# A change to a kernel

A Trainium2 kernel in raw Bass. Each change is traced through the code before it is run; then its result is given, and at the end why.

## The inputs

The reference program's inputs, by name, type and shape:

~~~text
x: float32 [8, 100, 256]
ctx_2048: float32 [8, 1444, 256]
mask_1xSxS2_ff0: float32 [1, 100, 1444]
g_xattn: float32 [2]
g_ffn: float32 [2]
L0_xattn_Wq: float32 [256, 2048]
L0_xattn_bq: float32 [2048]
L0_xattn_Wk: float32 [256, 512]
L0_xattn_bk: float32 [512]
L0_xattn_Wv: float32 [256, 512]
L0_xattn_bv: float32 [512]
L0_xattn_Wo: float32 [2048, 256]
L0_xattn_qn_w: float32 [128]
L0_xattn_kn_w: float32 [128]
L0_ffn_gate_weight: float32 [8, 256]
L0_ffn_wi: float32 [8, 256, 1024]
L0_ffn_wo: float32 [8, 1024, 256]
L1_xattn_Wq: float32 [256, 256]
L1_xattn_bq: float32 [256]
L1_xattn_Wkv: float32 [256, 512]
L1_xattn_bkv: float32 [512]
L1_xattn_Wp: float32 [256, 256]
L1_xattn_bp: float32 [256]
L1_ffn_Wr: float32 [8, 256]
L1_ffn_Wg: float32 [8, 176, 256]
L1_ffn_Wu: float32 [8, 176, 256]
L1_ffn_Wd: float32 [8, 256, 176]
L1_ffn_Wsg: float32 [352, 256]
L1_ffn_Wsu: float32 [352, 256]
L1_ffn_Wsd: float32 [256, 352]
~~~

## The kernel

This version passes the check below. Parts that the changes do not touch are left out, as marked.

~~~python
from contextlib import ExitStack
import itertools
import numpy as np
import concourse.bass as bass
from concourse import mybir
F32 = mybir.dt.float32
BF16 = mybir.dt.bfloat16
I16 = mybir.dt.int16
I32 = mybir.dt.int32
ALU = mybir.AluOpType
ACT = mybir.ActivationFunctionType
AX = mybir.AxisListType
P = 128
BANK = 512
B = 8
S = 100
T = B * S
NT = -(-T // P)
TR = T - (NT - 1) * P
SE = 1444
D = 256
DC = D // P
# ... lines 23 to 25 left out
ROUND = 12582912.0
class Space:
    def __init__(self, nc, ctx, stage):
        self.nc, self.ctx, self.stage, self.sems = nc, ctx, stage, []
        ctx.callback(self.release)
    def release(self):
        if self.sems:
            self.nc.clear_and_free_semaphores(self.sems)
            self.nc.all_engine_barrier()
    def sb(self, name, shape, dt=F32):
        return self.ctx.enter_context(self.nc.sbuf_tensor(f"{self.stage}_{name}", shape, dt))
    def ps(self, name, shape, dt=F32):
        return self.ctx.enter_context(self.nc.psum_tensor(f"{self.stage}_{name}", shape, dt))
    def sem(self, name):
        self.sems.append(self.nc.alloc_semaphore(f"{self.stage}_{name}"))
        return self.sems[-1]
class Chain:
    def __init__(self, eng, sem, base=0):
        self.eng, self.sem, self.base, self.n = eng, sem, base, 0
    def __call__(self, ins):
        self.n += 1
        ins.then_inc(self.sem, 1)
        self.eng.wait_ge(self.sem, self.base + self.n)
# ... lines 49 to 56 left out
        sp = Space(nc, ctx, "const")
        zeroed, made = sp.sem("zeroed"), sp.sem("made")
        block = ctx.enter_context(nc.Block())
        @block.gpsimd
        def _(pool):
            pool.memset(ident[:, :], 0.0).then_inc(zeroed, 1)
            pool.wait_ge(zeroed, 1)
            pool.affine_select(out=ident[:, :], in_=ident[:, :], compare_op=ALU.not_equal, fill=1.0, base=0,
                               pattern=[[-1, P]], channel_multiplier=1).then_inc(made, 1)
            pool.memset(ones[:, :], 1.0).then_inc(made, 1)
def layer_norm(nc, stage, ident, xres, xnT, xrow=None, x_src=None, g_src=None, gates=None, add_src=None, gate=None):
# ... lines 68 to 70 left out
        sp = Space(nc, ctx, stage)
        y = xrow if xrow is not None else sp.sb("y", [P, NT, D])
        junk = sp.sb("junk", [P, 2, D])
        add = sp.sb("add", [P, NT, D]) if add_src is not None else None
# ... lines 75 to 78 left out
        (g_in, cleared, summed, dve_own, mean_done, squared, var_done, sqrted, normed, turned, evac) = (sp.sem(n) for n in names)
        x_in = [sp.sem(f"x_in{i}") for i in range(3)]
        block = ctx.enter_context(nc.Block())
# ... lines 82 to 143 left out
        def _(pe):
            for j, (h, c) in enumerate(TURNS):
                for n in range(*HALVES[h]):
                    rows = P if n < NT - 1 else TR
                    at = (n - 4 * h) * P
                    if c == 0:
                        pe.wait_ge(normed, n + 1)
                    mm = pe.transpose(xt[j][:, at:at + rows], y[0:rows, n, c * P:(c + 1) * P],
                                      ident[0:rows, 0:rows])
                mm.then_inc(turned, 1)
NH, NKV, HD = 16, 4, 128
KC = -(-SE // P)
KR = SE - (KC - 1) * P
SOFT = float(HD) ** -0.5
def attention0(nc, ident, ones, xnT, ctxT, maskT, Wq, bq, Wk, bkT, Wv, bvT, Wo, qn_w, kn_w, out):
# ... lines 159 to 166 left out
    ORDER = (1, 2, 0)
    rows_of = lambda c: P if c < KC - 1 else KR
    rows_in = lambda n: P if n < NT - 1 else TR
    with ExitStack() as ctx:
        sp = Space(nc, ctx, "a0")
# ... lines 172 to 180 left out
        cx = sp.sb("cx", [P, 2, DC, SE])
# ... lines 182 to 191 left out
        wq = big[:, 0:4096].rearrange("p (c n) -> p c n", c=DC)
# ... lines 193 to 195 left out
        qst = sp.sb("qst", [P, 3, NH])
# ... lines 197 to 206 left out
        psum = sp.ps("banks", [P, 8, BANK])
        bank = [psum[:, i, :] for i in range(8)]
# ... lines 209 to 220 left out
        block = ctx.enter_context(nc.Block())
# ... lines 222 to 407 left out
        def _(dve):
# ... lines 409 to 481 left out
            def subtract(s):
# ... lines 483 to 527 left out
        def _(act):
# ... lines 529 to 570 left out
            def deviations(s):
# ... lines 572 to 575 left out
                act.activation(ksd[0:KR, KC - 1:KC], MB[0:KR, KC - 1:KC], ACT.Sqrt, bias=eps[0:KR, :],
                               scale=1.0 / HD).then_inc(k_sd, 1)
# ... lines 578 to 632 left out
def moe0(nc, ident, ones, xres, gate_col, xnT, xrow, gateT, wi, wo):
    HC = I0 // P
    W4 = 4 * CAP
    NS = 4
    with ExitStack() as ctx:
        sp = Space(nc, ctx, "m0")
        gw = sp.sb("gw", [P, DC, E0])
        before = sp.sb("before", [P, P])
# ... lines 641 to 652 left out
        psum = sp.ps("banks", [P, 8, BANK])
        bank = [psum[:, i, :] for i in range(8)]
# ... lines 655 to 660 left out
        w_in = [sp.sem(f"w_in{j}") for j in range(NS)]
        block = ctx.enter_context(nc.Block())
# ... lines 663 to 665 left out
        def _(pool):
            pool.memset(before[:, :], 1.0).then_inc(pool_own, 1)
            pool.iota(slot_no[:, :], [[1, CAP]], 0, 0, allow_small_or_imprecise_dtypes=True).then_inc(set_up, 1)
            pool.iota(index_weight[:, :, :], [[0, NT], [-1, E0]], E0, 0,
                      allow_small_or_imprecise_dtypes=True).then_inc(set_up, 1)
            pool.memset(gate[:, 0], 0.0).then_inc(set_up, 1)
            pool.wait_ge(pool_own, 1)
            pool.affine_select(out=before[:, :], in_=before[:, :], compare_op=ALU.is_gt, fill=0.0, base=0,
                               pattern=[[1, P]], channel_multiplier=-1).then_inc(set_up, 1)
        @block.sync
        def _(sync):
            sync.dma_start(gw[:, :, :], gateT.rearrange("(c p) e -> p c e", p=P)).then_inc(loaded, 16)
            for i in range(0, E0 // NS):
                for j in range(NS):
                    sync.wait_ge(e_ready, NS * i + j + 1)
                    sync.dma_start(wi_t[:, j, :, :],
                                   wi[NS * i + j].rearrange("(c p) n -> p c n", p=P)).then_inc(w_in[j], 16)
                    sync.dma_start(wo_t[:, j, :, :],
                                   wo[NS * i + j].rearrange("(c p) n -> p c n", p=P)).then_inc(w_in[j], 16)
        @block.vector
        def _(dve):
# ... lines 687 to 733 left out
        def _(act):
# ... lines 735 to 745 left out
        def _(pe):
# ... lines 747 to 813 left out
NROUT = E1 * F1 // P
NCH1 = -(-(E1 * F1 + FS1) // P)
TH = T // 2
def moe1(nc, ident, xres, gate_col, xnT, WrT, Wgu, Wd, out):
    ORDER = list(range(NROUT, NCH1)) + list(range(NROUT))
# ... lines 819 to 823 left out
    rows_of = lambda n: P if n < NT - 1 else TR
    with ExitStack() as ctx:
        sp = Space(nc, ctx, "m1")
# ... lines 827 to 841 left out
        psum = sp.ps("banks", [P, 8, BANK])
        bank = [psum[:, i, :] for i in range(8)]
# ... lines 844 to 850 left out
        block = ctx.enter_context(nc.Block())
        @block.gpsimd
        def _(pool):
# ... lines 854 to 869 left out
        def _(sync):
            sync.dma_start(gw[:, :, :], WrT.rearrange("(c p) e -> p c e", p=P)).then_inc(loaded, 16)
            for c in ORDER:
                sync.dma_start(wgu[:, c], Wgu[c]).then_inc(wgu_in[c], 16)
            sync.dma_start(wd[:, :, :], Wd.rearrange("c p d -> p c d")).then_inc(wd_in, 16)
            for n in range(NT):
                sync.wait_ge(o_done, n + 1)
                sync.dma_start(out[n * P:n * P + rows_of(n), :], res[0:rows_of(n), n, :]).then_inc(stored, 16)
            sync.wait_ge(stored, 16 * NT)
        @block.scalar
        def _(act):
# ... lines 881 to 894 left out
        def _(dve):
# ... lines 896 to 907 left out
            for i, (c, half) in enumerate(STEPS):
                to = gu[:, c, half * TH:(half + 1) * TH]
# ... lines 910 to 923 left out
        def _(pe):
# ... lines 925 to 967 left out
H1, HD1 = 16, 16
F16 = mybir.dt.float16
U8 = mybir.dt.uint8
NR = 4
RK = B * SE // NR
CH = 2 * -(-RK // (2 * P))
CR = (RK - (CH - 2) * P) // 2
# ... lines 975 to 1035 stand in the diff
                if r:
                    sync.wait_ge(cx_used, NM * (r - 1) + m + 1)
                at = m * BANK
# ... lines 1039 to 1151 stand in the diff
            mm.then_inc(vt_ready, 1)
            pe.wait_ge(vd_done, 1)
            for k in range(DC):
                mm = pe.matmul(xps[:, 1, k * P:(k + 1) * P], ones[:, :], vdiag[:, k, :], start=True, stop=True)
# ... lines 1156 to 1187 stand in the diff
                act.copy(vint[:, j % 2].rearrange("p h c d -> p c h d"),
                         vi[:, j % 2].rearrange("p c (h d) -> p c h d", h=H1)).then_inc(v_done, 1)
        @block.vector
        def _(dve):
            own = Chain(dve, own_)
# ... lines 1193 to 1226 stand in the diff
                    dve.wait_ge(split, t - 1)
                dve.tensor_tensor(by_head(kh), by_head(kq), scale(1), ALU.mult).then_inc(khat_done, 1)
                if t and t % 3 == 0:
                    magnitudes(t - 1)
            magnitudes(NU - 1)
# ... lines 1232 to 1349 stand in the diff
    UW = (3 * BANK, RK - 3 * BANK)
    UAT = (0, 3 * BANK)
    NU = 2 * NR
    VLAG = 2 * NU + 2
# ... lines 1354 to 1368 left out
    with ExitStack() as ctx:
        sp = Space(nc, ctx, "a1")
        kb = sp.sb("kb", [P, 2, RK], F16)
        vb = sp.sb("vb", [P, 2, NR * CH, HD1], BF16)
        qb = sp.sb("qb", [P, 2, NR, T], F16)
# ... lines 1374 to 1383 stand in the diff
        pt = sp.sb("pt", [P, NR, NB, 2, P], BF16)
        mx = sp.sb("mx", [P, 2, NU])
        nb = sp.sb("nb", [P, 2])
        sums = sp.sb("sums", [P, 3, QT1, NR])
        osc = sp.sb("osc", [P, 2, QT1])
        ao = sp.sb("ao", [P, NT, C])
        wp = sp.sb("wp", [P, DC, D])
        aoT = sc[:, 0, 0:DC * T].rearrange("p (c t) -> p c t", c=DC)
# ... lines 1392 to 1403 stand in the diff
        pt_in = [sp.sem(f"pt_in{g}") for g in range(NR)]
        block = ctx.enter_context(nc.Block())
        rng = lambda g: slice(32 * g, 32 * g + 32)
        def from_one(eng, sem, value):
            if value > 0:
                eng.wait_ge(sem, value)
        @block.sync
# ... lines 1411 to 1417 stand in the diff
                    sync.dma_start(qb[rng(g), par, g, :], q_dram[h]).then_inc(kv_in[par], 16)
                sync.dma_start(vb[:, par].rearrange("p c d -> p (c d)"),
                               v_dram[h].rearrange("p c d -> p (c d)")).then_inc(kv_in[par], 16)
# ... lines 1421 to 1427 stand in the diff
                    sync.wait_ge(pv_done, NR * left_at[lt - 1] + g + 1)
                sync.dma_start(vl[:, :, g * CH:(g + 1) * CH, :].rearrange("p h c d -> p h (c d)"),
                               v_dram[4 * lt:4 * lt + 4, :, g * CH:(g + 1) * CH, :].rearrange("h p c d -> p h (c d)")
                               ).then_inc(vl_in, 16)
            def turn(t, g):
                wait_apart(sync, exp_done, NR * t + g + 1, passed)
                if t:
                    wait_apart(sync, conv_done, NR * (t - 1) + g + 1, passed)
                sync.dma_start_transpose(pp[:, g], pi[:, g, :].bitcast(I16)).then_inc(pt_in[g], 16)
            left_loads = {}
            for lt in range(NLEFT):
                begin = left_at[lt - 1] + 4 if lt else 2
# ... lines 1440 to 1452 stand in the diff
            sync.wait_ge(set_up, 1)
            for t in range(NTILE):
                for g in range(NR):
                    turn(t, g)
                kind, h, qt = order[t]
                if kind == "main" and qt == 1 and h + 1 < H1:
                    if t >= 2:
                        wait_apart(sync, pv_done, NR * (t - 1), passed)
                    head(h + 1)
                if t in left_loads:
                    load, lt, g = left_loads[t]
                    load(lt, g)
        @block.gpsimd
        def _(pool):
            pool.memset(qb[:, 1], 0.0).then_inc(q_cleared[1], 1)
            pool.memset(pi[:, :, RK:], 0).then_inc(set_up, 1)
            for t in range(NTILE):
                for g in range(NR):
                    wait_apart(pool, pt_in[g], 16 * (t + 1), passed)
                    if t:
                        wait_apart(pool, pv_done, NR * (t - 1) + g + 1, passed)
                    pool.tensor_scalar(pt[:, g], pp[:, g].bitcast(U8).rearrange("p b (q s) -> p b s q", s=2),
                                       1.0, 0.0, ALU.mult, ALU.add).then_inc(conv_done, 1)
        @block.scalar
        def _(act):
            for t in range(NTILE):
                j = group_at[t]
                act.wait_ge(bias_done, t + 1)
                if j >= 3:
                    act.wait_ge(o_own, 2 * j - 5)
                for g in range(NR):
                    if t:
                        wait_apart(act, pt_in[g], 16 * t, passed)
                    act.activation(pi[:, g, 0:RK], sc[:, (NR * t + g) % NPAIR, :], ACT.Exp,
                                   bias=nb[:, t % 2:t % 2 + 1], scale=1.0,
                                   accum_out=sums[:, j % 3, order[t][2], g:g + 1]).then_inc(exp_done, 1)
# ... lines 1489 to 1497 stand in the diff
            def bias(t):
                dve.wait_ge(max_found, t + 1)
                if t >= 2:
                    dve.wait_ge(exp_done, NR * (t - 1))
                dve.tensor_scalar(nb[:, t % 2:t % 2 + 1], top[:, t % 2:t % 2 + 1], -1.0, LN255,
                                  ALU.mult, ALU.add).then_inc(bias_done, 1)
            def sum_up(j):
                dve.tensor_reduce(osc[:, 0, 0:groups[j][3]], sums[:, j % 3, 0:groups[j][3], :], AX.X, ALU.add).then_inc(o_own, 1)
# ... lines 1506 to 1508 left out
            def outputs(j):
                kind, h, first, count = groups[j]
# ... lines 1511 to 1565 left out
        def _(pe):
# ... lines 1567 to 1596 left out
            def weigh(what, tile, u):
                values, to = what
# ... lines 1599 to 1650 left out
                                   start=(c == 0), stop=(c == DC - 1))
                mm.then_inc(res_ready, 1)
def build_program(nc, a, out):
    def dram(name, shape, dt=F32):
# ... lines 1655 to 1664 stand in the diff
        constants(nc, ident, ones)
        xres, gates = sp.sb("xres", [P, NT, D]), sp.sb("gates", [P, 4])
        g_src = [a[n][0:1, i:i + 1] for i in range(2) for n in ("g_xattn", "g_ffn")]
        layer_norm(nc, "ln0", ident, xres, xnT, x_src=a["x"], g_src=g_src, gates=gates)
        attention0(nc, ident, ones, xnT, a["ctxT"], a["maskT"], a["Wq0"], a["bq0"], a["Wk0"], a["bk0T"], a["Wv0"],
                   a["bv0T"], a["Wo0"], a["qn_w"], a["kn_w"], add0.rearrange("(b s) d -> b s d", b=B))
        with nc.sbuf_tensor("all_xrow", [P, NT, D], F32) as xrow:
# ... lines 1672 to 1680 stand in the diff
    row = lambda v: v.reshape(1, -1)
    col = lambda v: v.reshape(-1, 1)
    pad = np.zeros((NCH1 * P - E1 * F1 - FS1, D), np.float32)
    rows = lambda routed, shared: np.concatenate([routed.reshape(E1 * F1, D), shared, pad]).reshape(NCH1, P, D)
# ... lines 1685 to 1711 left out
~~~

## The check

Each version is built for the chip and then run in the instruction-level simulator with its race detector on. The run must end, and the outputs must be finite and agree with the reference within bounds. A version can fail by a data race, a semaphore race, a deadlock, NaN or inf, wrong values, a read of memory that it has not written, or a refusal by the build. The simulator fills memory that was never written with NaN and refuses most reads of bytes that still belong to an earlier tile.

## Change 1, to the kernel above

~~~diff
--- before.py
+++ after.py
@@ -975,61 +975,78 @@
 NM = -(-RK // BANK)
 LW = RK - (NM - 1) * BANK
 LN255 = float(np.log(255.0))
+QSCALE = float(HD1) ** -0.5
 QT1 = T // P
 NMAIN = H1 * QT1
 NLEFT = H1 // 4
 NTILE = NMAIN + NLEFT
-def kv1(nc, ident, ones, ctxT, Wkv, bkv, k_dram, v_dram, sv_dram):
+def kvq1(nc, ident, ones, xres, gate_col, bp, xnT, Wq, bq, ctxT, Wkv, bkv, sq, svc, q_dram, k_dram, v_dram):
     NPAIR = CH // 2
     NU = NR * NPAIR
     assert NPAIR == 2 * NM
     rows_in = lambda t: P if t % NPAIR < NPAIR - 1 else CR
-    def keys_of(u, c):
-        at = 2 * u * P
-        return slice(at + c * P, at + (c + 1) * P) if u < NPAIR - 1 else slice(at + c, RK, 2)
+    keys_in = lambda t: (2, P) if t % NPAIR < NPAIR - 1 else (1, 2 * CR)
+    def key_block(u, c):
+        at = 2 * u * P + c * P
+        return slice(at, min(at + P, RK))
+    def value_block(u, c):
+        return slice(2 * u * P + c, min(2 * (u + 1) * P, RK), 2)
     C = H1 * HD1
-    NPIECE, ON_POOL = 8, (6, 7)
+    NPIECE = 8
     PC = NR * CH // NPIECE
-    ORDER = (0, 1, 6, 2, 3, 4, 7, 5)
+    NS = 4
     with ExitStack() as ctx:
         sp = Space(nc, ctx, "kv")
         w = sp.sb("w", [P, DC, 2 * C])
         bias = sp.sb("bias", [P, 2 * C])
-        brest = sp.sb("brest", [P, 2, C])
-        bsplit = sp.sb("bsplit", [P, C], BF16)
+        brest = sp.sb("brest", [P, 2, 2 * C])
+        bsplit = sp.sb("bsplit", [P, 2 * C], BF16)
+        wq = sp.sb("wq", [P, DC, C])
+        qbias = sp.sb("qbias", [P, C])
+        bpb = sp.sb("bpb", [P, D])
         ones16 = sp.sb("ones16", [P, P], BF16)
         cx = sp.sb("ctx", [P, DC, RK])
         vrow = sp.sb("vrow", [P, NR * CH, C])
-        vraw = sp.sb("vraw", [P, 2, 2, C])
         vi = sp.sb("vi", [P, 2, PC, C], I16)
-        vint = sp.sb("vint", [P, 4, H1, PC, HD1], BF16)
+        vint = sp.sb("vint", [P, 2, H1, PC, HD1], BF16)
         ki = sp.sb("ki", [P, 2, 2 * C], I16)
         kst = sp.sb("kst", [P, 2, 3, 2 * H1])
         khat = sp.sb("khat", [P, 2, 2 * C])
-        ksplit = sp.sb("ksplit", [P, 2, 2, H1, 2, HD1], F16)
-        kT = sp.sb("kT", [P, 2, 4, BANK], F16)
+        ksplit = sp.sb("ksplit", [P, NS, 4, 2, 4, 2, HD1], F16)
+        kT = sp.sb("kT", [P, NS, 4, 2 * P], F16)
         vabs = sp.sb("vabs", [P, 2, C])
-        vcol = sp.sb("vcol", [P, DC, 3])
+        vcol = sp.sb("vcol", [P, DC, 2])
+        later = vrow[:, 3 * CH:4 * CH, :].rearrange("p c n -> p (c n)")
+        q = later[:, 0:NT * C].rearrange("p (n c) -> p n c", n=NT)
+        qst = later[:, 1792:1792 + 3 * NT * H1].rearrange("p (i n h) -> p i n h", i=3, n=NT)
+        qi = later[:, 2200:2200 + NT * C // 2].bitcast(I16).rearrange("p (n c) -> p n c", n=NT)
+        qrep = later[:, 3100:3100 + NT * C].bitcast(F16).rearrange("p (n h s d) -> p n h s d", n=NT, h=H1, s=2)
+        qT = sp.sb("qT", [P, NT, 4, P], F16)
         vdiag = sp.sb("vdiag", [P, DC, P])
         vsc = sp.sb("vsc", [P, C])
-        id16 = sp.sb("id16", [P, P], F16)
-        kps = sp.ps("kp", [P, 2, 2, C])
-        vps = sp.ps("vp", [P, 2, 2, C])
-        tps = sp.ps("tp", [P, 2, 2, 4, P], F16)
+        kps = sp.ps("kp", [P, 3, 2, C])
+        vps = sp.ps("vp", [P, 3, 2, C])
         xps = sp.ps("xp", [P, 2, BANK])
-        names = ("w_in", "cx_used", "k_ready", "v_ready", "k_read", "v_evac", "v_added", "own", "khat_done",
-                 "hi_done", "split", "turned", "t_evac", "vm_ready", "vt_ready", "vd_done", "vs_ready", "vsc_done", "stored",
-                 "id_done", "v_cleared", "b_split", "vi_done", "vp_done", "vp_round", "v_done", "sv_done", "passed")
-        (w_in, cx_used, k_ready, v_ready, k_read, v_evac, v_added, own_, khat_done,
-         hi_done, split, turned, t_evac, vm_ready, vt_ready, vd_done, vs_ready, vsc_done, stored,
-         id_done, v_cleared, b_split, vi_done, vp_done, vp_round, v_done, sv_done, passed) = (sp.sem(n) for n in names)
+        names = ("w_in", "cx_used", "k_ready", "v_ready", "k_read", "v_evac", "own", "khat_done",
+                 "hi_done", "split", "vm_ready", "vt_ready", "vd_done", "vs_ready", "vsc_done",
+                 "v_cleared", "b_split", "vi_done", "v_done",
+                 "wq_in", "bp_in", "bp_own", "q_cleared", "q_ready", "q_evac", "q_scaled", "q_int", "q_rep", "q_turned", "q_stored")
+        (w_in, cx_used, k_ready, v_ready, k_read, v_evac, own_, khat_done,
+         hi_done, split, vm_ready, vt_ready, vd_done, vs_ready, vsc_done,
+         v_cleared, b_split, vi_done, v_done,
+         wq_in, bp_in, bp_own, q_cleared, q_ready, q_evac, q_scaled, q_int, q_rep, q_turned, q_stored) = (sp.sem(n) for n in names)
         cx_in = [sp.sem(f"cx_in{m}") for m in range(NM)]
-        stored_k = [sp.sem(f"stored_k{i}") for i in range(2)]
+        turned = [sp.sem(f"turned{i}") for i in range(NS)]
+        stored_k = [sp.sem(f"stored_k{i}") for i in range(NS)]
         stored_v = [sp.sem(f"stored_v{i}") for i in range(2)]
         block = ctx.enter_context(nc.Block())
         width = [BANK] * (NM - 1) + [LW]
+        q_rows = lambda n: P if n < NT - 1 else TR
+        q_out = [kps[:, n // 2, n % 2, :] for n in range(NT - 1)] + [vps[:, 0, 0, :]]
         @block.sync
         def _(sync):
+            sync.dma_start(wq[:, :, :], Wq.rearrange("(c p) n -> p c n", p=P)).then_inc(wq_in, 16)
+            sync.dma_start(qbias[:, :], bq.to_broadcast([P, C])).then_inc(wq_in, 16)
             sync.dma_start(bias[:, :], bkv.to_broadcast([P, 2 * C])).then_inc(w_in, 16)
             sync.dma_start(w[:, :, :], Wkv.rearrange("(c p) n -> p c n", p=P)).then_inc(w_in, 16)
             def load(r, m):
@@ -1039,113 +1056,118 @@
                 sync.dma_start(cx[:, :, at:at + width[m]],
                                ctxT[:, :, r * RK + at:r * RK + at + width[m]].rearrange("c p n -> p c n")
                                ).then_inc(cx_in[m], 16)
-            def store(r, m):
-                sync.wait_ge(t_evac, NPAIR * r + 2 * (m + 1))
+            def turn(t):
+                sync.wait_ge(split, t + 1)
+                if t >= NS:
+                    sync.wait_ge(stored_k[t % NS], 16 * (t // NS))
+                sync.dma_start_transpose(kT[:, t % NS].rearrange("p q (c n) -> p (q c) n", c=2),
+                                         ksplit[:, t % NS].rearrange("p q c h s d -> p (q c h s d)")
+                                         ).then_inc(turned[t % NS], 16)
+            def store(t):
+                r, u = divmod(t, NPAIR)
+                count, n = keys_in(t)
+                sync.wait_ge(turned[t % NS], 16 * (t // NS + 1))
+                sync.dma_start(k_dram[:, r, :, 2 * u * P:2 * u * P + count * n].rearrange("q p n -> p q n"),
+                               kT[:, t % NS, :, 0:count * n]).then_inc(stored_k[t % NS], 16)
+            def queries():
+                sync.wait_ge(q_scaled, 1)
                 for i in range(4):
-                    dst = k_dram.rearrange("(q i) (g r) n -> i g r q n", i=4, g=NR)
-                    dst = dst[i, r, :, :, m * BANK:m * BANK + width[m]]
-                    sync.dma_start(dst, kT[32 * i:32 * i + 32, m % 2, :, 0:width[m]]).then_inc(stored_k[m % 2], 16)
+                    sync.dma_start(sq[32 * i:32 * i + 32, NMAIN:NTILE],
+                                   qst[0:TR, 1, NT - 1, :].rearrange("t (l i) -> t i l", i=4)[:, i],
+                                   allow_slow_non_contiguous=True).then_inc(q_stored, 16)
+                sync.wait_ge(q_rep, NT)
+                sync.dma_start_transpose(qT[:, :, :, :].rearrange("p n q t -> p (n q) t"),
+                                         qrep.rearrange("p n h s d -> p (n h s d)")).then_inc(q_turned, 16)
+                sync.wait_ge(q_turned, 16)
+                for q4 in range(4):
+                    to = q_dram[4 * q4:4 * q4 + 4].rearrange("h p t -> (h p) t")
+                    sync.dma_start(to[:, 0:(NT - 1) * P].rearrange("p (n t) -> p n t", t=P), qT[:, 0:NT - 1, q4, :]
+                                   ).then_inc(q_stored, 16)
+                    sync.dma_start(to[:, (NT - 1) * P:T], qT[:, NT - 1, q4, 0:TR]).then_inc(q_stored, 16)
             for m in range(NM):
                 load(0, m)
-            for r in range(0, NR - 1):
-                for m in range(NM):
-                    store(r, m)
-                    load(r + 1, m)
-            for m in range(NM):
-                store(NR - 1, m)
-            sync.wait_ge(sv_done, 1)
-            sync.dma_start(sv_dram.rearrange("(c p) a -> p c a", p=P), vcol[:, :, 1:2],
-                           allow_slow_non_contiguous=True).then_inc(stored, 16)
-            for j in ORDER:
-                if j in ON_POOL:
-                    slot = 2 + ON_POOL.index(j)
-                    sync.wait_ge(vp_round, slot - 1)
-                else:
-                    slot = j % 2
-                    sync.wait_ge(v_done, j + 1)
+            sync.dma_start(bpb[:, :], bp.to_broadcast([P, D])).then_inc(bp_in, 16)
+            queries()
+            for t in range(NU):
+                r, u = divmod(t, NPAIR)
+                if u % 2 == 1 and r + 1 < NR:
+                    load(r + 1, u // 2)
+                turn(t)
+                if t >= 2:
+                    store(t - 2)
+            store(NU - 2)
+            store(NU - 1)
+            for j in range(NPIECE):
+                sync.wait_ge(v_done, j + 1)
                 at = slice(j * PC, (j + 1) * PC)
                 sync.dma_start(v_dram[:, :, at, :].rearrange("h p c d -> p h (c d)"),
-                               vint[:, slot].rearrange("p h c d -> p h (c d)")
-                               ).then_inc(stored if j in ON_POOL else stored_v[slot], 16)
-            sync.wait_ge(stored, 16 * (1 + len(ON_POOL)))
+                               vint[:, j % 2].rearrange("p h c d -> p h (c d)")).then_inc(stored_v[j % 2], 16)
+            sync.wait_ge(q_stored, 16 * 12)
             for i in range(2):
-                sync.wait_ge(stored_v[i], 16 * (NPIECE - len(ON_POOL)) // 2)
-            for i in range(2):
-                sync.wait_ge(stored_k[i], 16 * 4 * NR * NM // 2)
+                sync.wait_ge(stored_v[i], 16 * NPIECE // 2)
+            for i in range(NS):
+                sync.wait_ge(stored_k[i], 16 * NU // NS)
         @block.gpsimd
         def _(pool):
-            pool.tensor_copy(id16[:, :], ident[:, :]).then_inc(id_done, 1)
-            for r in range(NR):
+            pool.memset(q[:, NT - 1, :], 0.0).then_inc(q_cleared, 1)
+            for r in range(NR - 1):
                 i = pool.memset(vrow[:, (r + 1) * CH - 2:(r + 1) * CH, :], 0.0)
             i.then_inc(v_cleared, 1)
-            pool.wait_ge(w_in, 32)
-            pool.wait_ge(v_cleared, 1)
+            pool.wait_ge(bp_in, 16)
+            pool.tensor_scalar(bpb[:, :], bpb[:, :], gate_col, None, ALU.mult).then_inc(bp_own, 1)
+            pool.wait_ge(bp_own, 1)
+            pool.tensor_tensor(xres[:, :, :], xres[:, :, :], bpb[:, :].unsqueeze(1).to_broadcast([P, NT, D]),
+                               ALU.add).then_inc(bp_own, 1)
+            pool.wait_ge(q_rep, NT)
+            pool.memset(vrow[:, NR * CH - 2:NR * CH, :], 0.0).then_inc(v_cleared, 1)
             def lower(t):
-                n = rows_in(t)
-                kh = khat[0:n, t % 2, :].rearrange("p (c h d) -> p c h d", c=2, h=H1)
+                count, n = keys_in(t)
+                kh = khat[0:n, t % 2, :].rearrange("p (c q h d) -> p c q h d", c=2, q=4, h=4)
                 pool.wait_ge(hi_done, t + 1)
-                for c in range(2):
-                    i = pool.tensor_tensor(ksplit[0:n, t % 2, c, :, 1, :], kh[:, c], ksplit[0:n, t % 2, c, :, 0, :],
+                for c in range(count):
+                    i = pool.tensor_tensor(ksplit[0:n, t % NS, :, c, :, 1, :], kh[:, c], ksplit[0:n, t % NS, :, c, :, 0, :],
                                            ALU.subtract)
                 i.then_inc(split, 1)
             for t in range(NU):
-                n, at = rows_in(t), t // NPAIR * CH + 2 * (t % NPAIR)
-                pool.wait_ge(v_evac, t + 1)
-                pool.tensor_tensor(vrow[0:n, at:at + 2, :], vraw[0:n, t % 2, :, :],
-                                   bias[0:n, C:2 * C].unsqueeze(1).to_broadcast([n, 2, C]), ALU.add).then_inc(v_added, 1)
-                if t:
-                    lower(t - 1)
-            lower(NU - 1)
-            pool.wait_ge(vsc_done, 1)
-            for n, j in enumerate(ON_POOL):
-                v = vrow[:, j * PC:(j + 1) * PC, :]
-                pool.tensor_tensor(v, v, vsc[:, :].unsqueeze(1).to_broadcast([P, PC, C]), ALU.mult).then_inc(vp_done, 1)
-                pool.wait_ge(vp_done, n + 1)
-                pool.tensor_scalar(vint[:, 2 + n].rearrange("p h c d -> p c h d"),
-                                   v.rearrange("p c (h d) -> p c h d", h=H1), ROUND, ROUND, ALU.add,
-                                   ALU.subtract).then_inc(vp_round, 1)
+                lower(t)
         @block.tensor
         def _(pe):
+            pe.wait_ge(wq_in, 32)
+            for n in range(NT):
+                for k in range(DC):
+                    mm = pe.matmul(q_out[n][0:q_rows(n), :], xnT[:, k, n * P:n * P + q_rows(n)], wq[:, k, :],
+                                   start=(k == 0), stop=(k == DC - 1))
+                mm.then_inc(q_ready, 1)
             pe.wait_ge(w_in, 32)
-            pe.wait_ge(id_done, 1)
             pe.wait_ge(b_split, 1)
-            def turn(t):
-                n = rows_in(t)
-                pe.wait_ge(split, t + 1)
-                if t >= 2:
-                    pe.wait_ge(t_evac, t - 1)
-                for c in range(2):
-                    for q in range(4):
-                        mm = pe.transpose(tps[:, t % 2, c, q, 0:n],
-                                          ksplit[0:n, t % 2, c, 4 * q:4 * q + 4].rearrange("p h s d -> p (h s d)"),
-                                          id16[0:n, 0:n])
-                mm.then_inc(turned, 1)
             for t in range(NU):
                 r, u = divmod(t, NPAIR)
                 n = rows_in(t)
+                count, nk = keys_in(t)
                 if u % 2 == 0:
                     pe.wait_ge(cx_in[u // 2], 16 * (r + 1))
-                if t >= 2:
-                    pe.wait_ge(k_read, t - 1)
-                for c in range(2):
-                    pe.matmul(kps[0:n, t % 2, c, :], ones16[:, 0:n], bsplit[:, :], start=True, stop=False)
+                if t >= 3:
+                    pe.wait_ge(k_read, t - 2)
+                else:
+                    pe.wait_ge(q_evac, 2 * t + 2)
+                for c in range(count):
+                    pe.matmul(kps[0:nk, t % 3, c, :], ones16[:, 0:nk], bsplit[:, 0:C], start=True, stop=False)
                     for k in range(DC):
-                        mm = pe.matmul(kps[0:n, t % 2, c, :], cx[:, k, keys_of(u, c)], w[:, k, 0:C],
+                        mm = pe.matmul(kps[0:nk, t % 3, c, :], cx[:, k, key_block(u, c)], w[:, k, 0:C],
                                        start=False, stop=(k == DC - 1))
                 mm.then_inc(k_ready, 1)
-                if t >= 2:
-                    pe.wait_ge(v_evac, t - 1)
+                if t >= 3:
+                    pe.wait_ge(v_evac, t - 2)
+                elif t == 0:
+                    pe.wait_ge(q_evac, NT)
                 for c in range(2):
+                    pe.matmul(vps[0:n, t % 3, c, :], ones16[:, 0:n], bsplit[:, C:2 * C], start=True, stop=False)
                     for k in range(DC):
-                        mm = pe.matmul(vps[0:n, t % 2, c, :], cx[:, k, keys_of(u, c)], w[:, k, C:2 * C],
-                                       start=(k == 0), stop=(k == DC - 1))
+                        mm = pe.matmul(vps[0:n, t % 3, c, :], cx[:, k, value_block(u, c)], w[:, k, C:2 * C],
+                                       start=False, stop=(k == DC - 1))
                 mm.then_inc(v_ready, 1)
                 if u % 2 == 1:
                     pe.nop().then_inc(cx_used, 1)
-                if t >= 2:
-                    turn(t - 2)
-            turn(NU - 2)
-            turn(NU - 1)
             pe.wait_ge(vm_ready, 1)
             for k in range(DC):
                 mm = pe.transpose(xps[:, 0, k * P:(k + 1) * P], vabs[:, 0, k * P:(k + 1) * P], ident[:, :])
@@ -1156,32 +1178,28 @@
             mm.then_inc(vs_ready, 1)
         @block.scalar
         def _(act):
-            def out_of_psum(t):
-                n, u = rows_in(t), t % NPAIR
-                m = u // 2
-                used = NM // 2 * (t // NPAIR) + m // 2
-                if u % 2 == 0 and used:
-                    act.wait_ge(stored_k[m % 2], 16 * 4 * used)
-                act.wait_ge(turned, t + 1)
-                at = (u % 2) * 2 * P
-                act.copy(kT[:, m % 2, :, at:at + 2 * n].rearrange("p q (n c) -> p c q n", c=2),
-                         tps[:, t % 2, :, :, 0:n]).then_inc(t_evac, 1)
+            act.wait_ge(q_int, 1)
+            for n in range(NT):
+                act.copy(qrep[:, n], qi[:, n, :].rearrange("p (h d) -> p h d", h=H1).unsqueeze(2).to_broadcast([P, H1, 2, HD1])
+                         ).then_inc(q_rep, 1)
             for t in range(NU):
-                n = rows_in(t)
+                n, at = rows_in(t), t // NPAIR * CH + 2 * (t % NPAIR)
+                count, nk = keys_in(t)
                 act.wait_ge(v_ready, t + 1)
-                if t >= 2:
-                    act.wait_ge(v_added, t - 1)
-                act.copy(vraw[0:n, t % 2, :, :], vps[0:n, t % 2, :, :]).then_inc(v_evac, 1)
+                if t % NPAIR == NPAIR - 1:
+                    act.wait_ge(v_cleared, 1 if t < NU - 1 else 2)
+                if t == 3 * NPAIR:
+                    act.wait_ge(q_turned, 16)
+                    act.wait_ge(q_stored, 16 * 12)
+                act.copy(vrow[0:n, at:at + 2, :], vps[0:n, t % 3, :, :]).then_inc(v_evac, 1)
                 act.wait_ge(khat_done, t + 1)
-                if t >= 2:
-                    act.wait_ge(turned, t - 1)
-                act.copy(ksplit[0:n, t % 2, :, :, 0, :].rearrange("p c h d -> p (c h) d"),
-                         khat[0:n, t % 2, :].rearrange("p (g d) -> p g d", d=HD1)).then_inc(hi_done, 1)
-                if t >= 2:
-                    out_of_psum(t - 2)
-            out_of_psum(NU - 2)
-            out_of_psum(NU - 1)
-            for j in range(NPIECE - len(ON_POOL)):
+                if t >= NS:
+                    act.wait_ge(turned[t % NS], 16 * (t // NS))
+                for c in range(count):
+                    i = act.copy(ksplit[0:nk, t % NS, :, c, :, 0, :],
+                                 khat[0:nk, t % 2, c * C:(c + 1) * C].rearrange("p (q h d) -> p q h d", q=4, h=4))
+                i.then_inc(hi_done, 1)
+            for j in range(NPIECE):
                 act.wait_ge(vi_done, j + 1)
                 if j >= 2:
                     act.wait_ge(stored_v[j % 2], 16 * (j // 2))
@@ -1193,34 +1211,52 @@
             own(dve.memset(ones16[:, :], 1.0))
             own(dve.memset(bsplit[:, :], 0.0))
             own(dve.memset(vabs[:, 0, :], 0.0))
+            dve.wait_ge(q_cleared, 1)
+            dve.wait_ge(wq_in, 32)
+            for n in range(NT):
+                dve.wait_ge(q_ready, n + 1)
+                dve.tensor_tensor(q[0:q_rows(n), n, :], q_out[n][0:q_rows(n), :], qbias[0:q_rows(n), :],
+                                  ALU.add).then_inc(q_evac, 1)
             dve.wait_ge(w_in, 32)
-            own(dve.tensor_copy(bsplit[0:1, :], bias[0:1, 0:C]))
+            own(dve.tensor_copy(bsplit[0:1, :], bias[0:1, :]))
             for i, p in ((1, 32), (2, 64)):
-                own(dve.tensor_copy(bsplit[p:p + 1, :], bias[p:p + 1, 0:C]))
-                own(dve.tensor_tensor(brest[p:p + 1, 0, :], bias[p:p + 1, 0:C], bsplit[p:p + 1, :], ALU.subtract))
+                own(dve.tensor_copy(bsplit[p:p + 1, :], bias[p:p + 1, :]))
+                own(dve.tensor_tensor(brest[p:p + 1, 0, :], bias[p:p + 1, :], bsplit[p:p + 1, :], ALU.subtract))
                 own(dve.tensor_copy(bsplit[p:p + 1, :], brest[p:p + 1, 0, :]))
                 if i == 2:
                     own(dve.tensor_tensor(brest[p:p + 1, 1, :], brest[p:p + 1, 0, :], bsplit[p:p + 1, :], ALU.subtract))
                     own(dve.tensor_copy(bsplit[p:p + 1, :], brest[p:p + 1, 1, :]))
             dve.nop().then_inc(b_split, 1)
+            qh = q.rearrange("p n (h d) -> p n h d", h=H1)
+            dve.wait_ge(q_evac, NT)
+            own(dve.tensor_reduce(qst[:, 0], qh, AX.X, ALU.max, apply_absolute_value=True))
+            own(dve.tensor_scalar(qst[:, 1], qst[:, 0], QSCALE / 127.0, 1e-8, ALU.mult, ALU.max))
+            dve.nop().then_inc(q_scaled, 1)
+            own(dve.reciprocal(qst[:, 2], qst[:, 1]))
+            own(dve.tensor_scalar(qst[:, 2], qst[:, 2], QSCALE, None, ALU.mult))
+            dve.tensor_copy(sq[:, 0:NMAIN].rearrange("p (h n) -> p n h", h=H1), qst[:, 1, 0:QT1])
+            dve.tensor_tensor(qi.rearrange("p n (h d) -> p n h d", h=H1), qh,
+                              qst[:, 2].unsqueeze(3).to_broadcast([P, NT, H1, HD1]), ALU.mult).then_inc(q_int, 1)
             by_head = lambda ap: ap.rearrange("p (h d) -> p h d", d=HD1)
             def magnitudes(t):
                 j = t // 3
                 at = t // NPAIR * CH + 2 * (t % NPAIR)
-                dve.wait_ge(v_added, t + 1)
-                dve.wait_ge(v_cleared, 1)
+                dve.wait_ge(v_evac, t + 1)
+                if t % NPAIR == NPAIR - 1:
+                    dve.wait_ge(v_cleared, 1 if t < NU - 1 else 2)
                 own(dve.tensor_reduce(vabs[:, 1, :], vrow[:, at - 4:at + 2, :].rearrange("p c d -> p d c"), AX.X,
                                       ALU.max, apply_absolute_value=True))
                 own(dve.tensor_tensor(vabs[:, 0, :], vabs[:, 0, :], vabs[:, 1, :], ALU.max))
             for t in range(NU):
-                n, b = rows_in(t), t % 2
-                st, kh, kq = kst[0:n, b], khat[0:n, b, :], ki[0:n, b, :]
-                kp = kps[0:n, b].rearrange("p c n -> p (c n)")
-                scale = lambda i: st[:, i, :].unsqueeze(2).to_broadcast([n, 2 * H1, HD1])
+                (count, n), b = keys_in(t), t % 2
+                H = count * H1
+                st, kh, kq = kst[0:n, b], khat[0:n, b, 0:count * C], ki[0:n, b, 0:count * C]
+                kp = kps[0:n, t % 3, 0:count, :].rearrange("p c n -> p (c n)")
+                scale = lambda i: st[:, i, 0:H].unsqueeze(2).to_broadcast([n, H, HD1])
                 dve.wait_ge(k_ready, t + 1)
-                own(dve.tensor_reduce(st[:, 0, :], by_head(kp), AX.X, ALU.max, apply_absolute_value=True))
-                own(dve.tensor_scalar(st[:, 1, :], st[:, 0, :], 1.0 / 127.0, 1e-8, ALU.mult, ALU.max))
-                own(dve.reciprocal(st[:, 2, :], st[:, 1, :]))
+                own(dve.tensor_reduce(st[:, 0, 0:H], by_head(kp), AX.X, ALU.max, apply_absolute_value=True))
+                own(dve.tensor_scalar(st[:, 1, 0:H], st[:, 0, 0:H], 1.0 / 127.0, 1e-8, ALU.mult, ALU.max))
+                own(dve.reciprocal(st[:, 2, 0:H], st[:, 1, 0:H]))
                 dve.tensor_tensor(by_head(kq), by_head(kp), scale(2), ALU.mult).then_inc(k_read, 1)
                 dve.wait_ge(k_read, t + 1)
                 if t >= 2:
@@ -1232,118 +1268,20 @@
             dve.nop().then_inc(vm_ready, 1)
             dve.wait_ge(vt_ready, 1)
             own(dve.tensor_reduce(vcol[:, :, 0], xps[:, 0, 0:C].rearrange("p (k n) -> p k n", k=DC), AX.X, ALU.max))
-            own(dve.tensor_scalar(vcol[:, :, 1], vcol[:, :, 0], 1.0 / 127.0, 1e-8, ALU.mult, ALU.max))
-            dve.nop().then_inc(sv_done, 1)
-            own(dve.reciprocal(vcol[:, :, 2], vcol[:, :, 1]))
+            own(dve.tensor_scalar(svc[:, :], vcol[:, :, 0], 1.0 / 127.0, 1e-8, ALU.mult, ALU.max))
+            own(dve.reciprocal(vcol[:, :, 1], svc[:, :]))
             for k in range(DC):
-                own(dve.tensor_scalar(vdiag[:, k, :], ident[:, :], vcol[:, k, 2:3], None, ALU.mult))
+                own(dve.tensor_scalar(vdiag[:, k, :], ident[:, :], vcol[:, k, 1:2], None, ALU.mult))
             dve.nop().then_inc(vd_done, 1)
             dve.wait_ge(vs_ready, 1)
             dve.tensor_copy(vsc[:, :], xps[:, 1, 0:C]).then_inc(vsc_done, 1)
             dve.wait_ge(vsc_done, 1)
-            for j in range(NPIECE - len(ON_POOL)):
+            for j in range(NPIECE):
                 if j >= 2:
                     dve.wait_ge(v_done, j - 1)
                 dve.tensor_tensor(vi[:, j % 2], vrow[:, j * PC:(j + 1) * PC, :],
                                   vsc[:, :].unsqueeze(1).to_broadcast([P, PC, C]), ALU.mult).then_inc(vi_done, 1)
-def q1(nc, ident, xres, gate_col, bp, xnT, Wq, bq, q_dram, nsq_dram, nsql_dram):
-    C = H1 * HD1
-    scale = float(HD1) ** -0.5
-    with ExitStack() as ctx:
-        sp = Space(nc, ctx, "q1")
-        w = sp.sb("w", [P, DC, C])
-        bias = sp.sb("bias", [P, C])
-        q = sp.sb("q", [P, NT, C])
-        st = sp.sb("st", [P, 4, NT, H1])
-        nsq_t = sp.sb("nsq_t", [P, H1, QT1])
-        qrep = sp.sb("qrep", [P, NT, H1, 2, HD1], F16)
-        qT = sp.sb("qT", [P, 2, T], F16)
-        id16 = sp.sb("id16", [P, P], F16)
-        bpb = sp.sb("bpb", [P, D])
-        psum = sp.ps("qp", [P, 4, BANK])
-        tps = [sp.ps(f"tp{i}", [P, T], F16) for i in range(2)]
-        names = ("w_in", "q_ready", "own", "rep", "turned", "t_evac", "stored", "id_done", "nsq", "bp_in", "bp_own")
-        (w_in, q_ready, own_, rep, turned, t_evac, stored, id_done, nsq, bp_in, bp_own) = (
-            sp.sem(n) for n in names)
-        stored_q = [sp.sem(f"stored_q{i}") for i in range(2)]
-        block = ctx.enter_context(nc.Block())
-        rows_of = lambda n: P if n < NT - 1 else TR
-        @block.sync
-        def _(sync):
-            sync.dma_start(w[:, :, :], Wq.rearrange("(c p) n -> p c n", p=P)).then_inc(w_in, 16)
-            sync.dma_start(bias[:, :], bq.to_broadcast([P, C])).then_inc(w_in, 16)
-            sync.dma_start(bpb[:, :], bp.to_broadcast([P, D])).then_inc(bp_in, 16)
-            sync.wait_ge(nsq, 1)
-            sync.dma_start(nsq_dram, nsq_t[:, :, :].rearrange("p h n -> p (h n)")).then_inc(stored, 16)
-            sync.dma_start(nsql_dram, st[0:TR, 3, NT - 1, :]).then_inc(stored, 16)
-            for q4 in range(H1 // 4):
-                sync.wait_ge(t_evac, q4 + 1)
-                sync.dma_start(q_dram[4 * q4:4 * q4 + 4].rearrange("h p t -> (h p) t"),
-                               qT[:, q4 % 2, :]).then_inc(stored_q[q4 % 2], 16)
-            sync.wait_ge(stored, 32)
-            for i in range(2):
-                sync.wait_ge(stored_q[i], 16 * H1 // 8)
-        @block.gpsimd
-        def _(pool):
-            pool.tensor_copy(id16[:, :], ident[:, :]).then_inc(id_done, 1)
-            pool.memset(q[:, NT - 1, :], 0.0).then_inc(id_done, 1)
-            pool.wait_ge(bp_in, 16)
-            pool.tensor_scalar(bpb[:, :], bpb[:, :], gate_col, None, ALU.mult).then_inc(bp_own, 1)
-            pool.wait_ge(bp_own, 1)
-            pool.tensor_tensor(xres[:, :, :], xres[:, :, :], bpb[:, :].unsqueeze(1).to_broadcast([P, NT, D]), ALU.add)
-        @block.tensor
-        def _(pe):
-            pe.wait_ge(w_in, 32)
-            for n in range(NT):
-                rows = rows_of(n)
-                for k in range(DC):
-                    mm = pe.matmul(psum[0:rows, n // 2, (n % 2) * C:(n % 2 + 1) * C], xnT[:, k, n * P:n * P + rows],
-                                   w[:, k, :], start=(k == 0), stop=(k == DC - 1))
-                mm.then_inc(q_ready, 1)
-            pe.wait_ge(rep, 1)
-            pe.wait_ge(id_done, 2)
-            for q4 in range(H1 // 4):
-                if q4 >= 2:
-                    pe.wait_ge(t_evac, q4 - 1)
-                for n in range(NT):
-                    rows = rows_of(n)
-                    mm = pe.transpose(tps[q4 % 2][:, n * P:n * P + rows],
-                                      qrep[0:rows, n, 4 * q4:4 * q4 + 4].rearrange("p h s d -> p (h s d)"),
-                                      id16[0:rows, 0:rows])
-                mm.then_inc(turned, 1)
-        @block.scalar
-        def _(act):
-            for q4 in range(H1 // 4):
-                act.wait_ge(turned, q4 + 1)
-                if q4 >= 2:
-                    act.wait_ge(stored_q[q4 % 2], 16 * (q4 // 2))
-                act.copy(qT[:, q4 % 2, :], tps[q4 % 2][:, :]).then_inc(t_evac, 1)
-        @block.vector
-        def _(dve):
-            own = Chain(dve, own_)
-            dve.wait_ge(w_in, 32)
-            dve.wait_ge(id_done, 2)
-            for n in range(NT):
-                rows = rows_of(n)
-                if n % 2 == 0:
-                    dve.wait_ge(q_ready, min(n + 2, NT))
-                own(dve.tensor_tensor(q[0:rows, n, :], psum[0:rows, n // 2, (n % 2) * C:(n % 2 + 1) * C],
-                                      bias[0:rows, :], ALU.add))
-            qh = q[:, :, :].rearrange("p n (h d) -> p n h d", h=H1)
-            own(dve.tensor_scalar(q[:, :, :], q[:, :, :], scale, None, ALU.mult))
-            own(dve.tensor_reduce(st[:, 0], qh, AX.X, ALU.max, apply_absolute_value=True))
-            own(dve.tensor_scalar(st[:, 1], st[:, 0], 1.0 / 127.0, 1e-8, ALU.mult, ALU.max))
-            own(dve.reciprocal(st[:, 2], st[:, 1]))
-            own(dve.tensor_scalar(st[:, 3], st[:, 1], -1.0, None, ALU.mult))
-            dve.tensor_copy(nsq_t[:, :, :].rearrange("p h n -> p n h"), st[:, 3, 0:QT1]).then_inc(nsq, 1)
-            own(dve.tensor_tensor(qh, qh, st[:, 2].unsqueeze(3).to_broadcast([P, NT, H1, HD1]), ALU.mult))
-            own(dve.tensor_scalar(q[:, :, :], q[:, :, :], ROUND, ROUND, ALU.add, ALU.subtract))
-            for n in range(NT):
-                i = dve.tensor_copy(qrep[:, n], qh[:, n].unsqueeze(2).to_broadcast([P, H1, 2, HD1]))
-                own(i)
-            dve.nop().then_inc(rep, 1)
-            dve.nop().then_inc(own_, 1)
-def attention1(nc, ident, q_dram, nsq_dram, nsql_dram, k_dram, v_dram, sv_dram, Wp, xres, gate_col):
+def attention1(nc, ident, q_dram, k_dram, v_dram, sq, svc, Wp, xres, gate_col):
     C = H1 * HD1
     NPAIR = 6
     NB = CH // 2
@@ -1374,10 +1312,7 @@
         kl = sp.sb("kl", [P, 4, RK], F16)
         vl = sp.sb("vl", [P, 4, NR * CH, HD1], BF16)
         ql = sp.sb("ql", [P, H1, TR], F16)
-        nsq = sp.sb("nsq", [P, NTILE])
-        sq = sp.sb("sq", [P, NTILE])
         top = sp.sb("top", [P, 2])
-        svc = sp.sb("svc", [P, DC])
         sc = sp.sb("sc", [P, NPAIR, RK])
         pi = sp.sb("pi", [P, NR, NB * 2 * P], U8)
         pp = sp.sb("pp", [P, NR, NB, P], I16)
@@ -1392,12 +1327,12 @@
         psum = sp.ps("banks", [P, 8, BANK])
         flat = psum[:, :, :].rearrange("p b n -> p (b n)")
         OB = (6, 7)
-        names = ("nsq_in", "w_in", "kv_in0", "kv_in1", "vl_in", "a_ready", "a_done", "dve_ready", "bias_done", "exp_done",
+        names = ("w_in", "kv_in0", "kv_in1", "vl_in", "a_ready", "a_done", "bias_done", "exp_done",
                  "conv_done", "pv_done", "o_own", "o_evac", "set_up", "aot_ready", "aot_evac",
                  "res_ready", "res_done", "passed", "q_cleared0", "q_cleared1", "max_found")
-        (nsq_in, w_in, kv_in0, kv_in1, vl_in, a_ready, a_done, dve_ready, bias_done, exp_done, conv_done, pv_done, o_own, o_evac,
+        (w_in, kv_in0, kv_in1, vl_in, a_ready, a_done, bias_done, exp_done, conv_done, pv_done, o_own, o_evac,
          set_up, aot_ready, aot_evac, res_ready, res_done, passed, q_cleared0, q_cleared1, max_found) = (sp.sem(n) for n in names)
-        N_WEIGHTS, N_HEAD = 2 + NR, 16 * (2 + NR)
+        N_WEIGHTS, N_HEAD = 1 + NR, 16 * (1 + 2 * NR)
         kv_in = (kv_in0, kv_in1)
         q_cleared = (q_cleared0, q_cleared1)
         kl_in = [sp.sem(f"kl_in{g}") for g in range(NR)]
@@ -1411,7 +1346,8 @@
         def _(sync):
             def head(h):
                 par = h % 2
-                sync.dma_start(kb[:, par, :], k_dram[h]).then_inc(kv_in[par], 16)
+                for g in range(NR):
+                    sync.dma_start(kb[rng(g), par, :], k_dram[h // 4, g, rng(h % 4), :]).then_inc(kv_in[par], 16)
                 if h < 2:
                     sync.wait_ge(q_cleared[par], 1)
                 for g in range(NR):
@@ -1421,7 +1357,7 @@
             def left_keys(lt, g):
                 if lt:
                     sync.wait_ge(a_done, NU * left_at[lt - 1] + 2 * g + 2)
-                sync.dma_start(kl[rng(g), :, :], k_dram[4 * lt:4 * lt + 4, rng(g), :].rearrange("h p n -> p h n")
+                sync.dma_start(kl[rng(g), :, :], k_dram[lt, g].rearrange("(i r) n -> r i n", i=4)
                                ).then_inc(kl_in[g], 16)
             def left_values(lt, g):
                 if lt:
@@ -1440,13 +1376,6 @@
                 for n in range(2 * NR):
                     left_loads[begin + 2 * n] = (left_keys if n % 2 == 0 else left_values, lt, n // 2)
             head(0)
-            sync.dma_start(nsq[:, 0:NMAIN], nsq_dram).then_inc(nsq_in, 16)
-            for i in range(4):
-                sync.dma_start(nsq[32 * i:32 * i + 32, NMAIN:NTILE],
-                               nsql_dram.rearrange("t (l i) -> i t l", i=4)[i],
-                               allow_slow_non_contiguous=True).then_inc(nsq_in, 16)
-            sync.dma_start(svc[:, :], sv_dram.rearrange("(c p) a -> p (c a)", p=P),
-                           allow_slow_non_contiguous=True).then_inc(w_in, 16)
             for g in range(NR):
                 sync.dma_start(ql[rng(g)], q_dram[:, :, QT1 * P:T].rearrange("h p t -> p h t")).then_inc(w_in, 16)
             sync.dma_start(wp[:, :, :], Wp.rearrange("(c p) n -> p c n", p=P)).then_inc(w_in, 16)
@@ -1489,9 +1418,6 @@
         @block.vector
         def _(dve):
             dve.memset(qb[:, 0], 0.0).then_inc(q_cleared[0], 1)
-            dve.wait_ge(nsq_in, 16 * 5)
-            dve.tensor_scalar(sq[:, :], nsq[:, :], -1.0, None, ALU.mult).then_inc(dve_ready, 1)
-            dve.wait_ge(dve_ready, 1)
             def largest(t):
                 dve.wait_ge(a_done, NU * (t + 1))
                 dve.tensor_reduce(top[:, t % 2:t % 2 + 1], mx[:, t % 2, :], AX.X, ALU.max).then_inc(max_found, 1)
@@ -1655,10 +1581,8 @@
         return nc.dram_tensor(name, shape, dt, kind="Internal").ap()
     add0 = dram("add_0", (T, D))
     q_dram = dram("q_int", (H1, 2 * HD1, T), F16)
-    nsq_dram, nsql_dram = dram("q_scale", (P, NMAIN)), dram("q_scale_last", (TR, H1))
-    k_dram = dram("k_split", (H1, P, RK), F16)
+    k_dram = dram("k_split", (H1 // 4, NR, P, RK), F16)
     v_dram = dram("v_int", (H1, P, NR * CH, HD1), BF16)
-    sv_dram = dram("v_scale", (H1 * HD1, 1))
     with ExitStack() as ctx:
         sp = Space(nc, ctx, "all")
         ident, ones, xnT = sp.sb("ident", [P, P]), sp.sb("ones", [P, P]), sp.sb("xnT", [P, DC, T])
@@ -1672,9 +1596,10 @@
             layer_norm(nc, "ln1", ident, xres, xnT, xrow, add_src=add0, gate=gates[:, 0:1])
             moe0(nc, ident, ones, xres, gates[:, 1:2], xnT, xrow, a["gateT0"], a["wi0"], a["wo0"])
         layer_norm(nc, "ln2", ident, xres, xnT)
-        kv1(nc, ident, ones, a["ctxT"], a["Wkv1"], a["bkv1"], k_dram, v_dram, sv_dram)
-        q1(nc, ident, xres, gates[:, 2:3], a["bp1"], xnT, a["Wq1"], a["bq1"], q_dram, nsq_dram, nsql_dram)
-        attention1(nc, ident, q_dram, nsq_dram, nsql_dram, k_dram, v_dram, sv_dram, a["Wp1"], xres, gates[:, 2:3])
+        with nc.sbuf_tensor("all_sq", [P, NTILE], F32) as sq, nc.sbuf_tensor("all_svc", [P, DC], F32) as svc:
+            kvq1(nc, ident, ones, xres, gates[:, 2:3], a["bp1"], xnT, a["Wq1"], a["bq1"], a["ctxT"], a["Wkv1"], a["bkv1"],
+                 sq, svc, q_dram, k_dram, v_dram)
+            attention1(nc, ident, q_dram, k_dram, v_dram, sq, svc, a["Wp1"], xres, gates[:, 2:3])
         layer_norm(nc, "ln3", ident, xres, xnT)
         moe1(nc, ident, xres, gates[:, 3:4], xnT, a["gateT1"], a["Wgu1"], a["Wd1"], out)
 def lay_out(i):
~~~

### Trace

1. The hunks, in order.
   - `kv1` and `q1` become `kvq1`. `keys_of` splits into `key_block` and `value_block`. New SBUF tiles: `wq`, `qbias`, `bpb`, `qT`, a four-slot `ksplit`/`kT`. `q`, `qst`, `qi`, `qrep` alias `later`, which is `vrow` chunks 72 to 95.
   - PSUM: `kps` and `vps` get three slots each, `tps` goes, and `q_out` reuses `kps` and `vps`.
   - Sync: DMA transposes (`turn`), `store(t)`, `queries()`, loads interleaved with units.
   - Pool: `bp` work moves here; the value add and Pool rounding go.
   - Tensor: query matmuls first, transposes go, bias goes into the value matmul.
   - Scalar: `qrep` copies, direct writes of `vrow`.
   - Vector: query evacuation and scales; `svc` written in place.
   - `q1` is removed with its waits.
   - `attention1`: `k_dram` is reshaped, `nsq` loads go, counts change, and `sq`/`svc` come from the caller.

2. Constants. RK = 2888, CH = 24, CR = 36, NM = 6, NPAIR = 12, NU = 48, NT = 7, TR = 32, C = 256, PC = 12, NTILE = 100.

3. Key order. For u = 0, `key_block` gives keys 0..127 and 128..255. For u = 11 it gives 2816..2887, matching `keys_in` = (1, 72). Values at u = 11 are 2816+c with step 2, which is 36 rows per chunk, matching CR. The old scalar copy also put chunk c, row n at column 2n+c, so keys and values still correspond.

4. SBUF in `kvq1`, bytes per partition.
   - `vrow` 98304, `w` 4096, `bias` 2048, `brest` 4096, `bsplit` 1024, `wq` 2048, `qbias` 1024, `bpb` 1024, `ones16` 256: 113920.
   - `cx` 23104, `vi` 12288, `vint` 12288, `ki` 2048, `kst` 768, `khat` 4096: 168512.
   - `ksplit` 8192, `kT` 8192, `vabs` 2048, `vcol` 16, `qT` 7168, `vdiag` 1024, `vsc` 1024: 196176.
   - The outer tiles `ident`, `ones`, `xnT`, `xres`, `gates`, `sq`, `svc` are 15016, for 211192 in all. The usable space is about 208 KiB, so it fits by about 1,600 bytes, less small padding.

5. PSUM size: `kps` 3 banks, `vps` 3, `xps` 2. That is exactly 8, and slot t % 3 of `kps` is one bank holding both c halves.

6. Aliases in `later` (6144 words): `q` 0..1791, `qst` to 2127, `qi` 2200..3095, `qrep` 3100..4891. The late memset starts at word 5632. Does a value overwrite query data early? Values for r = 3 start at t = 36, and there `act.wait_ge(q_turned, 16)` and `act.wait_ge(q_stored, 16 * 12)` stand first. The stores number 4 scales plus 4 × 2, which is 12, so that closes.

7. Query rows 32..127 of n = 6: Pool clears them, and DVE waits `q_cleared` before writing rows 0..31. So `qst`, `qi` and `qrep` read written bytes. The transpose takes 3584 columns as 28 blocks of 128, matching `p (n q) t`.

8. Query evacuation. PE runs `q_out[n]` and increments `q_ready` after each n, with no wait between them. DVE runs `dve.wait_ge(q_ready, n + 1)` and then reads `q_out[n]`.
   - n = 0 is `kps[:, 0, 0, :]`; n = 1 is `kps[:, 0, 1, :]`. Both halves are 1024 bytes of the same 2 KiB bank.
   - At `q_ready` = 1, DVE may read bank 0, columns 0..255, on 128 partitions, while PE goes straight on to write columns 256..511 of bank 0 on the same partitions.
   - Does anything hold PE back? PE's only wait is `pe.wait_ge(wq_in, 32)`. Nothing holds DVE to `q_ready` 2 either. Its other waits, such as `q_cleared` and `wq_in`, do not concern n = 1.
   - The removed `q1` had the same bank pairing with `if n % 2 == 0: dve.wait_ge(q_ready, min(n + 2, NT))`, so DVE read only after both halves were written. That wait went with the block.
   - The Trainium skill's PSUM page says two engines in one bank × quadrant at once collide even at disjoint columns, and that the guard must be per bank.
   - The pairs (0,1), (2,3) and (4,5) are all exposed; n = 6 is alone in `vps` slot 0. This suspicion stays open as a fault.

9. Later reuse of those banks. Unit t = 0 waits `q_evac` 2, t = 1 waits 4, t = 2 waits 6: whole banks. `vps` slot 0 waits `q_evac` 7. From t = 3, `k_read` t-2 and `v_evac` t-2 cover the tile three units back. These are bank-exact.

10. Ring of `ksplit` and `kT`. At t = 4 the scalar waits `turned[0]` ≥ 16 before writing slot 0, and Pool's lower half follows `hi_done`. Sync transposes after `split`, and waits `stored_k[0]` ≥ 16 before reusing `kT`. At t = 11 only 72 rows and c = 0 are fresh in slot 3, but t = 3 and t = 7 wrote the rest, and `store` takes only 72 columns. At the end each slot has 12 DMAs, equal to `16 * NU // NS`. All transposes are on the sync queue, so they form one stream.

11. Deadlock? Sync at t = 1 does load(1, 0), which needs `cx_used` 1 from unit 1. PE reaches that from `q_evac` and `cx_in` alone. At t = 47, `act` needs `v_cleared` 2, which Pool gives after `q_rep`, before its `lower` loop. `queries()` needs only DVE and scalar work from the start. No cycle appears.

12. `attention1` counts. A head is 4 key, 4 query and 1 value DMA, 9 × 16, equal to `16 * (1 + 2 * NR)`. Weights are 4 `ql` plus `wp`, equal to `1 + NR`. `k_dram[h // 4, g, rng(h % 4), :]` is 32 rows of RK, matching `kb[rng(g)]`. `sq` gets columns 0..95 from DVE and 96..99 from DMA; `svc` comes from DVE, all in the earlier block. The readers of `sq` and `svc` are left out.

13. Weighing. Shapes, counts, space and ring waits close. The open item is step 8: a DVE read and a PE write in one PSUM bank with no order between them. It is met at the first query pair, and PE's next matmul naturally follows the very increment that releases DVE. The residual doubt is whether the detector judges by bank or by byte. The forecast is a PSUM bank conflict reported as a data race.

Verdict before the run: it fails with a data race (chance of passing: 14 in 100).

### Result

The version failed with a data race.

~~~text
PsumBankConflict: PSUM bank conflict (core 0): DVE READ(kv_kp) and the earlier PE WRITE(kv_kp) both use PSUM bank 0, partitions 0-31, and nothing orders them: the earlier instruction is PE instruction #3036 and engine DVE is only synchronized with PE instructions through #3034.
Prior Instruction I-9138 :  PE Matmult out=[dt.float32@kv_kp_set+256:[[1536, 128], [1, 256]]] in=[dt.float32@kv_wq_set+256:[[512, 128], [1, 256]], dt.float32@all_xnT_set+928:[[1600, 128], [1, 128]]] start_tensor_calc=False stop_tensor_calc=True tile_size=(128, 128) tile_position=(0, 0)  update:S[kv_q_ready]++1
Current Instruction I-10192 : DVE TensorTensor wait:S[kv_q_ready]>=1 out=[dt.float32@kv_vrow_set+18432:[[24576, 128], [1, 256]]] in=[dt.float32@kv_kp_set:[[1536, 128], [1, 256]], dt.float32@kv_qbias_set:[[256, 128], [1, 256]]] op=AluOpType.add  update:S[kv_q_evac]++1
~~~

## Trying a fix

Step 8 found it: `kv_q_ready`>=1 covers only n = 0, while the PE Matmult writing `kv_kp` at +256 belongs to n = 1 in bank 0. The DVE wait must cover both queries of each `kps` bank: 2, 2, 4, 4, 6, 6, then 7.

~~~diff
--- before.py
+++ after.py
@@ -1215,5 +1215,5 @@
             dve.wait_ge(wq_in, 32)
             for n in range(NT):
-                dve.wait_ge(q_ready, n + 1)
+                dve.wait_ge(q_ready, min(n + 2 - n % 2, NT))
                 dve.tensor_tensor(q[0:q_rows(n), n, :], q_out[n][0:q_rows(n), :], qbias[0:q_rows(n), :],
                                   ALU.add).then_inc(q_evac, 1)
~~~

Every DVE read of a query bank now follows its last PE query write, and the `q_evac` waits before reuse already cover whole banks. PE writes all seven queries without waiting on DVE, so the larger counts bring no deadlock, and they stop at 7. Space and increments are unchanged. The remaining risk is a later fault hidden by this early stop, such as the DMA transpose layout or the reuse of `later`. Chance of passing: 77 in 100.

The patched version failed with a data race.

~~~text
RaceCondition: Single-core race (core 0)
WRITE(kv_ctx) without proper synchronization with prior op READ(kv_ctx) which is PE instruction #3060, but this WRITE is only synchronized with PE instructions through #3058. The current op is SDMA packets on HWDGE queue of SP (qSPDynamicHW) engines 0,1,2,3,4,5,6,7,8,9,10,11,12,13,14,15 (#79 on engine 0).
Prior Instruction I-9168 :  PE Matmult out=[dt.float32@kv_kp_set+512:[[1536, 128], [1, 256]]] in=[dt.float32@kv_w_set:[[1024, 128], [1, 256]], dt.float32@kv_ctx_set+256:[[5776, 128], [1, 128]]] start_tensor_calc=False stop_tensor_calc=False tile_size=(128, 128) tile_position=(0, 0) 
[cut]
~~~

### A second try, on top of the first

The query conflict no longer appears; the first try cured it, and a second fault hidden behind it shows. Matmult #3060 is unit 1's first key product: `kv_kp` +512 is slot 1, `kv_ctx` +256 its keys. Units 0 and 1 run #3047 to #3058 and #3059 to #3070, so #3058 ends unit 0. `load(1, 0)` waits `cx_used` 1, which comes from `pe.nop()`. That sequencer instruction does not wait for completion. The removed `store` waited for `t_evac` before each reload and ordered both units; change 1 now puts `load(r + 1, u // 2)` before `turn(t)`, where `split` reaches only unit 0. The reload needs completion of the second unit's last matmul, which `v_ready` carries: count NPAIR * (r - 1) + 2 * m + 2. The message is cut after the prior instruction.

~~~diff
--- before.py
+++ after.py
@@ -1028,9 +1028,9 @@
         vps = sp.ps("vp", [P, 3, 2, C])
         xps = sp.ps("xp", [P, 2, BANK])
-        names = ("w_in", "cx_used", "k_ready", "v_ready", "k_read", "v_evac", "own", "khat_done",
+        names = ("w_in", "k_ready", "v_ready", "k_read", "v_evac", "own", "khat_done",
                  "hi_done", "split", "vm_ready", "vt_ready", "vd_done", "vs_ready", "vsc_done",
                  "v_cleared", "b_split", "vi_done", "v_done",
                  "wq_in", "bp_in", "bp_own", "q_cleared", "q_ready", "q_evac", "q_scaled", "q_int", "q_rep", "q_turned", "q_stored")
-        (w_in, cx_used, k_ready, v_ready, k_read, v_evac, own_, khat_done,
+        (w_in, k_ready, v_ready, k_read, v_evac, own_, khat_done,
          hi_done, split, vm_ready, vt_ready, vd_done, vs_ready, vsc_done,
          v_cleared, b_split, vi_done, v_done,
@@ -1052,5 +1052,5 @@
             def load(r, m):
                 if r:
-                    sync.wait_ge(cx_used, NM * (r - 1) + m + 1)
+                    sync.wait_ge(v_ready, NPAIR * (r - 1) + 2 * m + 2)
                 at = m * BANK
                 sync.dma_start(cx[:, :, at:at + width[m]],
@@ -1167,6 +1167,4 @@
                                        start=False, stop=(k == DC - 1))
                 mm.then_inc(v_ready, 1)
-                if u % 2 == 1:
-                    pe.nop().then_inc(cx_used, 1)
             pe.wait_ge(vm_ready, 1)
             for k in range(DC):
~~~

The last value matmul of units 1, 3, 5 and so on follows every key and value read of the two units, so each reload starts after them. The first count is 2 and the largest is 24 + 10 + 2 = 36, within the 48 increments. PE reaches unit t with evacuations of earlier units only, so Sync waiting there makes no cycle. Another hidden race or a wrong transpose layout remains possible. Chance of passing: 77 in 100.

The patched version passed the check.

The pass confirms both mends together, though the patched version was not run on a chip. The run of the first try no longer reported the bank conflict. The patch cures both faults; it gives up the overlap of DVE's read of a pair's first query with PE's write of the second. The second forecast's "evacuations of earlier units only" is false: PE also waits `wq_in`, `w_in`, `b_split`, `q_evac` in units 0 to 2, and `cx_in` at even units. None of these waits makes a cycle.

## Why change 1 failed

The rule is bank × quadrant, from the message and from the Trainium skill's PSUM page, which reports a hardware error and wrong data for a TensorE write beside a VectorE read, even at disjoint columns. The deleted `q1` also packed two n per bank, and its paired `q_ready` wait protected these reads. A run on a chip would meet this if the two overlap in time; not run.

The second rule: a reload of an input buffer must be ordered after the completion of every read of it, by an increment on the last reader or by later work that is itself ordered after the reads. The same page says that an increment on a trailing nop can fire while the matmul is still in flight, and that it belongs on the engine instruction itself. Before the change the nop was no better, but the store's wait on later work stood before each reload.

The trace in hindsight. Step 8 decided the first fault, with the right bank, pair and removed wait. Step 11 has two false phrases. It says PE reaches unit 1 "from `q_evac` and `cx_in` alone", but PE also waits `wq_in` 32, `w_in` 32 and `b_split` 1. It says `queries()` "needs only DVE and scalar work", but DVE there waits `q_cleared` from Pool, `q_ready` from PE, and the loads. Neither addition makes a cycle. Step 11 asked only whether `cx_used` is reached, and no step asked whether it marks that the reads of `cx` are complete, although step 13 says that ring waits close. The second run shows that they did not, and the patched version drops that nop. The byte sum of step 4 recounts to 211192. Step 12 left the readers of `sq` and `svc` unseen. The first result settles step 13's doubt: for two engines in PSUM the checker judges by bank × quadrant, not by byte.

To carry over. When matmul outputs move into shared PSUM banks and a reader's wait is rewritten per output, check that every write and read of two engines in one bank and quadrant are ordered, whichever of the two goes first, even where their columns differ. When a reload moves ahead of a wait, check that the waits still before it order it after the completed reads.
